# A change to a kernel

A Trainium2 kernel in raw Bass. Each change is traced through the code before it is run; then its result is given, and at the end why.

## The inputs

From the reference program:

~~~python
kernel_name = 'mk_conv_seq_d2_conv_nhwc256_4ca787'
~~~

The reference program's inputs, by name, type and shape:

~~~text
x: float32 [4, 64, 256, 256]
L0_conv_z: float32 [1, 256, 33]
L0_conv_Xw1: float32 [33, 64]
L0_conv_Xb1: float32 [64]
L0_conv_Xw2: float32 [64, 64]
L0_conv_Xb2: float32 [64]
L0_conv_Xw3: float32 [64, 64]
L0_conv_Xb3: float32 [64]
L0_conv_Xwo: float32 [64, 64]
L0_conv_Xfreq: float32 [1, 64]
L0_conv_Yw1: float32 [33, 64]
L0_conv_Yb1: float32 [64]
L0_conv_Yw2: float32 [64, 64]
L0_conv_Yb2: float32 [64]
L0_conv_Yw3: float32 [64, 64]
L0_conv_Yb3: float32 [64]
L0_conv_Ywo: float32 [64, 64]
L0_conv_Yfreq: float32 [1, 64]
L0_conv_bias: float32 [64]
L1_conv_weights: float32 [64, 256, 256]
L1_conv_gamma: float32 [64]
L1_conv_beta: float32 [64]
~~~

## The kernel

This version passes the check below. Parts that the changes do not touch are left out, as marked.

~~~python
import math
from contextlib import ExitStack
import concourse.bass as bass
import numpy as np
from concourse import mybir
F32 = mybir.dt.float32
F32R = mybir.dt.float32r
ALU = mybir.AluOpType
ACT = mybir.ActivationFunctionType
P = 128
BLOCKS = 2
SIDE = P * BLOCKS
EMB = 33
ORDER = 64
PAD = P + SIDE
BN_EPS = 1e-5
COL_ZT, COL_W1 = 0, SIDE
COL_BIAS, COL_FREQ = COL_W1 + P, COL_W1 + P + 3
COL_W2, COL_W3, COL_WO = (COL_FREQ + 1 + i * P for i in range(3))
COL_DECAY = COL_WO + P
COL_CHAN = COL_DECAY + SIDE
ROUND_MAGIC = 1.5 * 2.0 ** 23
TWO_PI_BELOW = float(np.nextafter(np.float32(2.0 * math.pi), np.float32(0.0)))
WARM_FIRST, WARM_LAYER, WARM_TOEPLITZ = 3, 3, 28
UNROLL = 8
LOAD_AHEAD = 4
LAG_T = 1
LAG_W, LAG_U, LAG_Z, LAG_RED = 2, 2, 3, 4
LAG_MEAN = 6
LAG_SPREAD, LAG_NORM = 7, 9
LAG_LOAD_XT, LAG_LOAD_T, LAG_LOAD_W, LAG_LOAD_X = 1, 3, 3, 5
LAG_STORE = LOAD_AHEAD + LAG_NORM + 1
END_STEPS = 1
class Step:
    def __init__(self, body, place):
        self.body, self.place = body, place
    def static(self):
        return isinstance(self.body, int)
    def number(self, offset=0):
        return self.body * UNROLL + (self.place + offset)
    def channel(self, offset=0):
        return self.body * (UNROLL // 2) + (self.place // 2 + offset)
    def trail(self, lag):
        return Step(self.body, self.place - lag)
    def first_of_channel(self):
        return self.place % 2 == 0
    def half(self):
        return self.place % 2
    def slot(self, n):
        return self.place % n
    def ring(self, n):
        return self.place // 2 % n
    def turn(self, n):
        return self.body * (UNROLL // (2 * n)) + (self.place // 2 // n + 1)
def run_steps(engine, pairs, fill, last_lag, stage):
    for s in range(fill):
        stage(Step(s // UNROLL, s % UNROLL))
    with engine.Fori(fill // UNROLL, pairs // UNROLL) as body:
        for place in range(UNROLL):
            stage(Step(body, place))
    for s in range(pairs, pairs + last_lag + 1):
        stage(Step(s // UNROLL, s % UNROLL))
def build(nc, x, xt, wt, params, out):
    CH, IMGS = xt.shape[0], xt.shape[2]
    PAIR = IMGS // 2
    PAIRS = CH * 2
    assert IMGS == 4 and PAIRS % UNROLL == 0
    GROUPS = IMGS * BLOCKS
    XR = 4
    NPARAM = params.shape[1]
    def active(st):
        return not st.static() or 0 <= st.number() < PAIRS
    def starts(st):
        return st.first_of_channel() and active(st)
    def ending(st, count):
        return st.static() and PAIRS - count <= st.number() < PAIRS
    def second_pair(st):
        return st.static() and st.number() == 1
    def wait(eng, sem, st, offset):
        if not st.static() or st.number(offset) > 0:
            eng.wait_ge(sem, st.number(offset))
    def wait_chan(eng, sem, st, offset):
        if not st.static() or st.channel(offset) > 0:
            eng.wait_ge(sem, st.channel(offset))
    with ExitStack() as ctx:
        def sb(name, shape, dt=F32):
            return ctx.enter_context(nc.sbuf_tensor(name, shape, dt))
        def ps(name, shape):
            return ctx.enter_context(nc.psum_tensor(name, shape, F32))
        def sem(name):
            return ctx.enter_context(nc.semaphore(name))
        pad_dram = nc.dram_tensor("filters_padded", [2, CH, PAD], F32, kind="Internal")
        par = sb("par", [P, NPARAM])
        freq_turns = sb("freq_turns", [P, 1])
        ones = sb("ones", [P, P], F32R)
        minus_half = sb("minus_half", [P, 1])
# ... lines 97 to 100 left out
        toep_whole = sb("toep_whole", [P, XR, 2, SIDE])
        toep = sb("toep", [P, 2, 2, 2, SIDE], F32R)
        uh = sb("uh", [P, 2, BLOCKS, PAIR, SIDE], F32R)
        ul = sb("ul", [P, 2, BLOCKS, PAIR, SIDE], F32R)
        z_sb = sb("z_sb", [P, XR, 2, BLOCKS, PAIR, SIDE])
# ... lines 106 to 111 left out
        products = sb("products", [P, 2, BLOCKS, PAIR, SIDE], mybir.dt.bfloat16)
        red = sb("red", [P, XR, GROUPS])
        stat = sb("stat", [P, XR, GROUPS, 6])
        mv = sb("mv", [P, XR, 2])
        dev = sb("dev", [P, XR, 1])
        moment = sb("moment", [P, XR, 1])
        to_average = sb("to_average", [P, XR, 4], F32R)
        averages = sb("averages", [P, XR, 2])
        veps = sb("veps", [P, XR, 1])
        rstd = sb("rstd", [P, XR, 1])
        gain = sb("gain", [P, XR, 1])
        spacer = sb("spacer", [P, 1])
        centred = sb("centred", [P, XR, GROUPS])
        shift0 = sb("shift0", [P, XR, GROUPS])
        shift = sb("shift", [P, XR, GROUPS])
        early = [z_sb[:, i].rearrange("p c k b w -> p (c k b w)") for i in range(XR)]
        filt = early[2][:, 0:PAD]
        arg, turns, part, hid = (early[3][:, i * SIDE:(i + 1) * SIDE] for i in range(4))
        HALVES = [slice(P * i, P * (i + 1)) for i in range(2)]
        ps_u = ps("ps_u", [P, BLOCKS, PAIR, SIDE])
        ps_z = ps("ps_z", [P, BLOCKS, PAIR, SIDE])
        ps_c = ps("ps_c", [P, BLOCKS, PAIR, SIDE])
        ps_avg = ps("ps_avg", [P, 4])
        first_landed = sem("first_landed")
        weights_landed = sem("weights_landed")
        rest_landed = sem("rest_landed")
        const_ready = sem("const_ready")
# ... lines 139 to 147 left out
        th_ready = sem("th_ready")
        tl_ready = sem("tl_ready")
# ... lines 150 to 161 left out
        bn_ready = sem("bn_ready")
        red_ready = sem("red_ready")
        shifted = sem("shifted")
        mv_ready = sem("mv_ready")
        mean_high = sem("mean_high")
        mean_in = sem("mean_in")
        averaged = sem("averaged")
        averages_ready = sem("averages_ready")
        dev_ready = sem("dev_ready")
        moment_ready = sem("moment_ready")
        moment_high = sem("moment_high")
        moment_in = sem("moment_in")
        veps_ready = sem("veps_ready")
        rstd_ready = sem("rstd_ready")
        gain_ready = sem("gain_ready")
        centred_ready = sem("centred_ready")
        shift0_ready = sem("shift0_ready")
        shift_ready = sem("shift_ready")
        norm_done = sem("norm_done")
        last_done = sem("last_done")
        stored = [sem(f"stored{h}") for h in range(2)]
        def chan_value(kind, st):
            return par[:, bass.ds(st.channel(COL_CHAN + kind * CH), 1)]
        def u_bank(us):
            return ps_c if second_pair(us) else ps_u
        block = ctx.enter_context(nc.Block())
        @block.sync
        def _(sp):
            for start, end, landed in ((0, COL_W2, first_landed), (COL_W2, COL_DECAY, weights_landed),
                                       (COL_DECAY, NPARAM, rest_landed)):
                sp.dma_start(par[:, start:end], params[:, start:end]).then_inc(landed, 16)
            def load_xt(m, slot):
                sp.dma_start(xt_sb[:, slot, :, :, :].rearrange("p b k h -> p (b k h)"),
                             xt[m, :, :, :, :].rearrange("p b k h -> p (b k h)"))\
                    .then_inc(xt_landed[slot], 16)
            def load_x(m, h, slot):
                sp.dma_start(x_sb[:, slot, :, :, :].rearrange("p k b w -> p (k b w)"),
                             x[m, :, h, :, :, :].rearrange("p k b w -> p (k b w)"))\
                    .then_inc(x_landed[slot], 16)
            def load_w(m, slot):
                sp.dma_start(w_sb[:, slot, :, :].rearrange("p k w -> p (k w)"),
                             wt[m, :, :, :].rearrange("p k w -> p (k w)"))\
                    .then_inc(w_landed[slot], 16)
            def load_toeplitz(m, slot):
                src = bass.AP(pad_dram, m * PAD + 1, [[1, P], [CH * PAD, 2], [1, SIDE]])
                sp.dma_start(toep_whole[:, slot, :, :], src).then_inc(t_landed[slot], 16)
            load_xt(0, 0)
            load_w(0, 0)
            load_xt(1, 1)
            sp.wait_ge(filt_ready, 1)
            sp.dma_start(pad_dram[:, :, :].rearrange("f c n -> (f c) n"), filt[:, :])\
                .then_inc(filt_stored, 16)
            sp.wait_ge(filt_stored, 16)
            def stage(st):
                done = st.trail(LAG_STORE)
                if active(done):
                    m, h = done.channel(), done.half()
                    normed = z_sb[:, done.ring(XR), h] if ending(done, 4) else out_sb[:, h]
                    if ending(done, 3):
                        sp.wait_ge(last_done, done.number() - (PAIRS - 3) + 1)
                    else:
                        wait(sp, norm_done, done, 1)
                    sp.dma_start(out[m, :, h, :, :, :].rearrange("p k b w -> p (k b w)"),
                                 normed.rearrange("p k b w -> p (k b w)"))\
                        .then_inc(stored[h], 16)
                ts = st.trail(LAG_LOAD_T)
                if starts(ts):
                    wait(sp, u_done, ts, -2 * XR + 2)
                    load_toeplitz(ts.channel(), ts.ring(XR))
                ws = st.trail(LAG_LOAD_W)
                if starts(ws) and not (ws.static() and ws.channel() < 1):
                    wait_chan(sp, wl_ready, ws, -1)
                    load_w(ws.channel(), ws.ring(2))
                xs = st.trail(LAG_LOAD_X)
                if active(xs):
                    wait(sp, z_ready, xs, -3)
                    load_x(xs.channel(), xs.half(), xs.slot(4))
                ts = st.trail(LAG_LOAD_XT)
                if starts(ts) and not (ts.static() and ts.channel() < 2):
                    wait(sp, u_done, ts, -2 * XR + 2)
                    load_xt(ts.channel(), ts.ring(XR))
            run_steps(sp, PAIRS, 2 * UNROLL, LAG_STORE, stage)
            for h in range(2):
                sp.wait_ge(stored[h], 16 * CH)
        @block.gpsimd
        def _(pool):
            nc.gpsimd.memset(filt[:, 0:P], 0.0).then_inc(const_ready, 1)
            nc.gpsimd.memset(ones[:, :].bitcast(F32), 1.0 / P).then_inc(const_ready, 1)
            nc.gpsimd.memset(minus_half[:, :], -0.5).then_inc(const_ready, 1)
            nc.gpsimd.memset(to_average[:, :, :].bitcast(F32), 0.0).then_inc(const_ready, 1)
            pool.wait_ge(const_ready, 4)
            def stage(st):
                co = st.trail(LAG_NORM)
                if starts(co):
                    r = co.ring(XR)
                    wait_chan(pool, veps_ready, co, 2)
                    nc.gpsimd.tensor_tensor(rstd[:, r], veps[:, r], minus_half[:, :], ALU.pow)\
                        .then_inc(rstd_ready, 1)
                    wait_chan(pool, rstd_ready, co, 1)
                    nc.gpsimd.tensor_tensor(gain[:, r], rstd[:, r], chan_value(1, co), ALU.mult)\
                        .then_inc(gain_ready, 1)
                    wait_chan(pool, averages_ready, co, 1 + ending(co, 4) + ending(co, 2))
                    nc.gpsimd.tensor_tensor(centred[:, r], red[:, r],
                                            averages[:, r, 0:1].broadcast_to([P, GROUPS]), ALU.subtract)\
                        .then_inc(centred_ready, 1)
                    wait_chan(pool, gain_ready, co, 1)
                    wait_chan(pool, centred_ready, co, 1)
                    nc.gpsimd.tensor_tensor(shift0[:, r], centred[:, r],
                                            gain[:, r].broadcast_to([P, GROUPS]), ALU.mult)\
                        .then_inc(shift0_ready, 1)
                    wait_chan(pool, shift0_ready, co, 1)
                    nc.gpsimd.tensor_tensor(shift[:, r], shift0[:, r],
                                            chan_value(2, co).broadcast_to([P, GROUPS]), ALU.add)\
                        .then_inc(shift_ready, 1)
                if active(st):
                    wait(pool, xh_ready, st, 1)
                    r, h = st.ring(XR), st.half()
                    nc.gpsimd.tensor_tensor(xl[:, st.slot(4)], xt_sb[:, r, PAIR * h:PAIR * (h + 1)],
                                            xh[:, st.slot(4)].bitcast(F32), ALU.subtract)\
                        .then_inc(xl_ready, 1)
                ws = st.trail(LAG_W)
                if starts(ws):
                    r = ws.ring(2)
                    wait_chan(pool, wh_ready, ws, 1)
                    nc.gpsimd.tensor_tensor(wl[:, r], w_sb[:, r], wh[:, r].bitcast(F32),
                                            ALU.subtract).then_inc(wl_ready, 1)
                zs = st.trail(LAG_Z)
                if active(zs) and not ending(zs, 2):
                    wait(pool, zh_ready, zs, 1)
                    r, h = zs.ring(XR), zs.half()
                    nc.gpsimd.tensor_tensor(zl[:, zs.slot(2)], z_sb[:, r, h],
                                            zh[:, zs.slot(2)].bitcast(F32), ALU.subtract)\
                        .then_inc(zl_ready, 1)
            run_steps(pool, PAIRS, 2 * UNROLL, LAG_NORM + 1, stage)
        @block.scalar
        def _(act):
            for layer in range(3):
                for i, half in enumerate(HALVES):
                    act.wait_ge(reduced, 6 * layer + 6 + i)
                    nc.scalar.activation(hid[:, half], part[:, half], ACT.Sin, scale=TWO_PI_BELOW)\
                        .then_inc(hid_ready, 1)
            def stage(st):
                if active(st):
                    r, h = st.ring(XR), st.half()
                    if h == 0:
                        act.wait_ge(xt_landed[r], st.turn(XR) * 16)
                    wait(act, u_done, st, -3)
                    nc.scalar.activation(xh[:, st.slot(4)], xt_sb[:, r, PAIR * h:PAIR * (h + 1)],
                                         ACT.Copy).then_inc(xh_ready, 1)
                ts = st.trail(LAG_T)
                if starts(ts):
                    r = ts.ring(XR)
                    act.wait_ge(t_landed[r], ts.turn(XR) * 16)
                    wait(act, y_done, ts, -2)
                    nc.scalar.activation(toep[:, ts.ring(2), :, 0], toep_whole[:, r], ACT.Copy)\
                        .then_inc(th_ready, 1)
                ws = st.trail(LAG_W)
                if starts(ws):
                    r = ws.ring(2)
                    act.wait_ge(w_landed[r], ws.turn(2) * 16)
                    wait(act, c_done, ws, -2)
                    nc.scalar.activation(wh[:, r], w_sb[:, r], ACT.Copy).then_inc(wh_ready, 1)
                us = st.trail(LAG_U)
                if active(us):
                    wait(act, u_done, us, 1)
                    wait(act, y_done, us, -1)
                    nc.scalar.activation(uh[:, us.slot(2)], u_bank(us)[:, :, :, :], ACT.Copy)\
                        .then_inc(uh_ready, 1)
                no = st.trail(LAG_NORM)
                if active(no) and not ending(no, 3):
                    if no.first_of_channel():
                        wait_chan(act, shift_ready, no, 1)
                    r, h = no.ring(XR), no.half()
                    to = out_sb[:, h]
                    if ending(no, 4):
                        to = z_sb[:, r, h]
                    elif not no.static() or no.channel() > 0:
                        act.wait_ge(stored[h], no.channel() * 16)
                    for k in range(BLOCKS):
                        for b in range(PAIR):
                            g = (h * BLOCKS + k) * PAIR + b
                            last = nc.scalar.activation(to[:, k, b], z_sb[:, r, h, k, b], ACT.Identity,
                                                        bias=shift[:, r, g:g + 1], scale=gain[:, r])
                    last.then_inc(norm_done, 1)
                zs = st.trail(LAG_Z)
                if active(zs):
                    wait(act, z_ready, zs, 1)
                    wait(act, c_done, zs, -1)
                    r, h = zs.ring(XR), zs.half()
                    nc.scalar.activation(zh[:, zs.slot(2)], z_sb[:, r, h],
                                         ACT.Copy).then_inc(zh_ready, 1)
            run_steps(act, PAIRS, 2 * UNROLL, LAG_NORM, stage)
        @block.tensor
        def _(pe):
            def mm(o, a, b, start, stop):
                return nc.tensor.matmul(o, a, b, start=start, stop=stop)
            def keep_warm(count):
                for _ in range(count):
                    mm(ps_c[:, 0], ones[:, :], ones[:, :].unsqueeze(1).broadcast_to([P, SIDE * PAIR // P, P]), True, True)
            pe.wait_ge(const_ready, 4)
            keep_warm(WARM_FIRST)
            pe.wait_ge(first_landed, 16)
            for i, half in enumerate(HALVES):
                mm(ps_u[:, i, 0, 0:P], par[0:EMB, COL_W1:COL_W1 + P],
                   par[0:EMB, COL_ZT + half.start:COL_ZT + half.stop], True, True).then_inc(layer_done, 1)
            pe.wait_ge(weights_landed, 16)
            for layer, col in enumerate((COL_W2, COL_W3, COL_WO)):
                keep_warm(WARM_LAYER)
# ... lines 370 to 375 left out
            def product_y(zs):
                wait(pe, ul_ready, zs, 1)
                wait(pe, z_ready, zs, 0)
                s, t = zs.slot(2), zs.ring(2)
                for a in range(BLOCKS):
                    for h in range(a + 1):
                        cols = slice(P * (a - h), P * (a - h + 1))
                        t_h, t_l = toep[:, t, 0, 0, cols], toep[:, t, 0, 1, cols]
                        mm(ps_z[:, a], t_h, uh[:, s, h], h == 0, False)
                        mm(ps_z[:, a], t_h, ul[:, s, h], False, False)
                        last = mm(ps_z[:, a], t_l, uh[:, s, h], False, h == a)
                last.then_inc(y_done, 1)
            def product_c(cs, bank):
                wait_chan(pe, wl_ready, cs, 1)
                wait(pe, zl_ready, cs, 1)
                s, w = cs.slot(2), cs.ring(2)
                for a in range(BLOCKS):
                    for k in range(BLOCKS):
                        w_h, w_l = wh[:, w, k, P * a:P * (a + 1)], wl[:, w, k, P * a:P * (a + 1)]
                        mm(bank[:, a], w_h, zh[:, s, k], k == 0, False)
                        mm(bank[:, a], w_h, zl[:, s, k], False, False)
                        last = mm(bank[:, a], w_l, zh[:, s, k], False, k == BLOCKS - 1)
                last.then_inc(c_done, 1)
            def average(slot):
                mm(ps_avg[:, :], ones[:, :], to_average[:, slot], True, True).then_inc(averaged, 1)
            def stage(st):
                us = st.trail(LAG_U)
                if active(us):
                    r, t = us.ring(XR), us.ring(2)
                    if us.first_of_channel():
                        wait_chan(pe, tl_ready, us, 1)
                    wait(pe, xl_ready, us, 1)
                    if not second_pair(us):
                        wait(pe, ul_ready, us, 0)
                    s = us.slot(4)
                    for h in range(BLOCKS):
                        rows = slice(P * h, P * (h + 1))
                        for b in range(PAIR):
                            o = u_bank(us)[:, h, b, :]
                            mm(o, xh[:, s, b, 0, rows], toep[:, t, 1, 0, :], True, False)
                            mm(o, xh[:, s, b, 0, rows], toep[:, t, 1, 1, :], False, False)
                            mm(o, xl[:, s, b, 0, rows], toep[:, t, 1, 0, :], False, False)
                            last = mm(o[:, P:SIDE], xt_sb[:, r, PAIR * us.half() + b, 1, rows],
                                      toep_whole[:, r, 1, 0:P], False, True)
                    last.then_inc(u_done, 1)
                zs = st.trail(LAG_Z)
                if active(zs):
                    product_y(zs)
                cs = st.trail(LAG_RED)
                if active(cs):
                    wait(pe, red_ready, cs, 0)
                    product_c(cs, ps_c)
                ms = st.trail(LAG_MEAN)
                if starts(ms):
                    wait_chan(pe, mean_in, ms, 1)
                    wait_chan(pe, moment_in, ms, 0)
                    wait_chan(pe, averages_ready, ms, 0)
                    average(ms.ring(XR))
            run_steps(pe, PAIRS, UNROLL, END_STEPS, stage)
            end = [Step(0, i) for i in range(PAIRS - 2, PAIRS)]
            product_y(end[1])
            pe.wait_ge(moment_in, CH - 2)
            pe.wait_ge(averages_ready, CH - 2)
            average((CH - 2) % XR)
            pe.wait_ge(red_ready, PAIRS - 2)
            product_c(end[0], ps_c)
            product_c(end[1], ps_u)
            for i, channel in enumerate((CH - 2, CH - 1)):
                pe.wait_ge(mean_in, channel + 1)
                pe.wait_ge(averages_ready, CH - 1 + 2 * i)
                average(channel % XR)
                pe.wait_ge(moment_in, channel + 1)
                pe.wait_ge(averages_ready, CH + 2 * i)
                average((channel + 1) % XR)
        @block.vector
        def _(dve):
            dve.wait_ge(first_landed, 16)
            nc.vector.tensor_scalar(freq_turns[:, :], par[:, COL_FREQ:COL_FREQ + 1], 1.0 / (2.0 * math.pi),
                                    None, ALU.mult).then_inc(reduced, 1)
            for layer in range(3):
                for i, half in enumerate(HALVES):
                    dve.wait_ge(layer_done, 2 * layer + 1 + i)
                    dve.wait_ge(reduced, 6 * layer + 1 + i)
                    nc.vector.tensor_scalar(arg[:, half], ps_u[:, i, 0, 0:P],
                                            par[:, COL_BIAS + layer:COL_BIAS + layer + 1],
                                            freq_turns[:, 0:1], ALU.add, ALU.mult).then_inc(reduced, 1)
                for i, half in enumerate(HALVES):
                    dve.wait_ge(reduced, 6 * layer + 2 + i)
                    nc.vector.tensor_scalar(turns[:, half], arg[:, half], ROUND_MAGIC, ROUND_MAGIC,
                                            ALU.add, ALU.subtract).then_inc(reduced, 1)
                for i, half in enumerate(HALVES):
                    dve.wait_ge(reduced, 6 * layer + 4 + i)
# ... lines 468 to 472 left out
            dve.wait_ge(rest_landed, 16)
            dve.wait_ge(const_ready, 4)
            nc.vector.tensor_tensor(filt[:, P:PAD].rearrange("p (i n) -> p i n", i=2), ps_u[:, :, 0, 0:P],
                                    par[:, COL_DECAY:COL_DECAY + SIDE].rearrange("p (i n) -> p i n", i=2),
                                    ALU.mult).then_inc(filt_ready, 1)
            def read_averages(slot):
                nc.vector.tensor_reduce(averages[:, slot].unsqueeze(2),
                                        ps_avg[:, :].rearrange("p (q h) -> p q h", h=2),
                                        mybir.AxisListType.X, ALU.add).then_inc(averages_ready, 1)
            def add_epsilon(slot):
                nc.vector.tensor_scalar(veps[:, (slot - 1) % XR], averages[:, slot, 1:2], BN_EPS, None,
                                        ALU.add).then_inc(veps_ready, 1)
            def second_moment(vs):
                r, after = vs.ring(XR), (vs.ring(XR) + 1) % XR
                nc.vector.tensor_scalar(dev[:, r], mv[:, r, 0:1], averages[:, r, 0:1], None,
                                        ALU.subtract).then_inc(dev_ready, 1)
                wait_chan(dve, dev_ready, vs, 1)
                nc.vector.scalar_tensor_tensor(out=moment[:, r], in0=dev[:, r], scalar=dev[:, r],
                                               in1=mv[:, r, 1:2], op0=ALU.mult, op1=ALU.add)\
                    .then_inc(moment_ready, 1)
                wait_chan(dve, moment_ready, vs, 1)
                nc.vector.tensor_copy(to_average[:, after, 2:3], moment[:, r]).then_inc(moment_high, 1)
                wait_chan(dve, moment_high, vs, 1)
                nc.vector.tensor_tensor(to_average[:, after, 3:4], moment[:, r],
                                        to_average[:, after, 2:3].bitcast(F32), ALU.subtract)\
                    .then_inc(moment_in, 1)
            def mean_of_partition(ms):
                r = ms.ring(XR)
                wait(dve, red_ready, ms, 2)
                wait(dve, bn_ready, ms, 2)
                means = stat[:, r].rearrange("p g (h s) -> p g h s", h=2)[:, :, :, 1]
                nc.vector.tensor_tensor(
                    means, means,
                    red[:, r].unsqueeze(2).broadcast_to([P, GROUPS, 2]),
                    ALU.add).then_inc(shifted, 1)
                wait_chan(dve, shifted, ms, 1)
                nc.vector.memset(spacer[:, :], 0.0)
                nc.vector.bn_aggr(mv[:, r], stat[:, r].rearrange("p g s -> p (g s)"))\
                    .then_inc(mv_ready, 1)
                wait_chan(dve, mv_ready, ms, 1)
                nc.vector.tensor_copy(to_average[:, r, 0:1], mv[:, r, 0:1]).then_inc(mean_high, 1)
                wait_chan(dve, mean_high, ms, 1)
                nc.vector.tensor_tensor(to_average[:, r, 1:2], mv[:, r, 0:1],
                                        to_average[:, r, 0:1].bitcast(F32), ALU.subtract)\
                    .then_inc(mean_in, 1)
            def whole_z(zs):
                r, h = zs.ring(XR), zs.half()
                dve.wait_ge(x_landed[zs.slot(4)], zs.turn(2) * 16)
                wait(dve, norm_done, zs, 1 - 2 * XR)
                wait(dve, y_done, zs, 1)
                nc.vector.scalar_tensor_tensor(
                    out=z_sb[:, r, h].rearrange("p k b w -> p (k b w)"),
                    in0=x_sb[:, zs.slot(4)].rearrange("p k b w -> p (k b w)"),
                    scalar=chan_value(0, zs), in1=ps_z[:, :, :, :].rearrange("p k b w -> p (k b w)"),
                    op0=ALU.mult, op1=ALU.add).then_inc(z_ready, 1)
            def low_z(zs):
                wait(dve, zh_ready, zs, 1)
                wait(dve, zl_ready, zs, 0)
                nc.vector.tensor_tensor(zl[:, zs.slot(2)], z_sb[:, zs.ring(XR), zs.half()],
                                        zh[:, zs.slot(2)].bitcast(F32), ALU.subtract)\
                    .then_inc(zl_ready, 1)
            def reduce_rows(cs, bank):
                r, h = cs.ring(XR), cs.half()
                wait(dve, c_done, cs, 1)
                for k in range(BLOCKS):
                    for b in range(PAIR):
                        g = (h * BLOCKS + k) * PAIR + b
                        last = nc.vector.tensor_tensor_reduce(
                            products[:, cs.slot(2), k, b], z_sb[:, r, h, k, b], bank[:, k, b],
                            1.0 / math.sqrt(SIDE), 0.0, ALU.mult, ALU.add, red[:, r, g:g + 1])
                last.then_inc(red_ready, 1)
            def statistics(zs):
                wait(dve, z_ready, zs, 1)
                r, h = zs.ring(XR), zs.half()
                for k in range(BLOCKS):
                    for b in range(PAIR):
                        last = nc.vector.bn_stats(stat[:, r, (h * BLOCKS + k) * PAIR + b],
                                                  z_sb[:, r, h, k, b])
                last.then_inc(bn_ready, 1)
            def stage(st):
                vs = st.trail(LAG_SPREAD)
                if starts(vs):
                    wait_chan(dve, averaged, vs, 1)
                    read_averages(vs.ring(XR))
                    wait_chan(dve, averages_ready, vs, 1)
                    add_epsilon(vs.ring(XR))
                    second_moment(vs)
                ts = st.trail(LAG_T)
                if starts(ts):
                    t = ts.ring(2)
                    wait_chan(dve, th_ready, ts, 1)
                    nc.vector.tensor_tensor(toep[:, t, :, 1], toep_whole[:, ts.ring(XR)],
                                            toep[:, t, :, 0].bitcast(F32), ALU.subtract)\
                        .then_inc(tl_ready, 1)
                ms = st.trail(LAG_MEAN)
                if starts(ms):
                    mean_of_partition(ms)
                us = st.trail(LAG_U)
                if active(us):
                    wait(dve, uh_ready, us, 1)
                    nc.vector.tensor_tensor(ul[:, us.slot(2)], u_bank(us)[:, :, :, :],
                                            uh[:, us.slot(2)].bitcast(F32), ALU.subtract)\
                        .then_inc(ul_ready, 1)
                zs = st.trail(LAG_Z)
                if active(zs):
                    whole_z(zs)
                cs = st.trail(LAG_RED)
                if active(cs):
                    reduce_rows(cs, ps_c)
                if active(zs) and not ending(zs, 2):
                    statistics(zs)
            run_steps(dve, PAIRS, 2 * UNROLL, END_STEPS, stage)
            end = [Step(0, i) for i in range(PAIRS - 2, PAIRS)]
            before, final = Step(0, PAIRS - 4), Step(0, PAIRS - 2)
            def next_average(count, slot):
                dve.wait_ge(averaged, count)
                read_averages(slot)
                dve.wait_ge(averages_ready, count)
            low_z(end[0])
            whole_z(end[1])
            next_average(CH - 1, before.ring(XR))
            add_epsilon(before.ring(XR))
            statistics(end[0])
            low_z(end[1])
            reduce_rows(end[0], ps_c)
            mean_of_partition(before)
            statistics(end[1])
            next_average(CH, before.ring(XR))
            second_moment(before)
            reduce_rows(end[1], ps_u)
            next_average(CH + 1, final.ring(XR))
            add_epsilon(final.ring(XR))
            mean_of_partition(final)
            next_average(CH + 2, final.ring(XR))
            second_moment(final)
            next_average(CH + 3, CH % XR)
            add_epsilon(CH % XR)
            for i in range(PAIRS - 3, PAIRS):
                r, h = i // 2 % XR, i % 2
                dve.wait_ge(shift_ready, i // 2 + 1)
                for k in range(BLOCKS):
                    for b in range(PAIR):
                        g = (h * BLOCKS + k) * PAIR + b
                        rows = z_sb[:, r, h, k, b]
                        last = nc.vector.tensor_scalar(rows, rows, gain[:, r], shift[:, r, g:g + 1],
                                                       ALU.mult, ALU.add)
                last.then_inc(last_done, 1)
def decay_rows(channels):
    t = np.linspace(0.0, 1.0, SIDE).astype(np.float32)
    deltas = np.linspace(math.log(0.01) / 1.5, math.log(0.01) / 0.3, channels).astype(np.float32)
    decay = np.exp((-t[None, :] * np.abs(deltas)[:, None]).astype(np.float32))
    return np.concatenate([decay, decay / np.float32(2 * SIDE)]).astype(np.float32)
def kernel(**inputs):
# ... lines 626 to 652 left out
    args = [nc.dram_tensor(n, v.shape, mybir.dt.from_np(v.dtype), kind="ExternalInput").ap()
            for n, v in arrays.items()]
    out = nc.dram_tensor("out", x_in.shape, F32, kind="ExternalOutput").ap()
# ... lines 656 to 660 left out
~~~

## The check

Each version is built for the chip and then run in the instruction-level simulator with its race detector on. The run must end, and the outputs must be finite and agree with the reference within bounds. A version can fail by a data race, a semaphore race, a deadlock, NaN or inf, wrong values, a read of memory that it has not written, or a refusal by the build. The simulator fills memory that was never written with NaN and refuses most reads of bytes that still belong to an earlier tile.

## Change 1, to the kernel above

~~~diff
--- before.py
+++ after.py
@@ -27,7 +27,7 @@
 LAG_T = 1
 LAG_W, LAG_U, LAG_Z, LAG_RED = 2, 2, 3, 4
 LAG_MEAN = 6
-LAG_SPREAD, LAG_NORM = 7, 9
+LAG_SPREAD, LAG_POWER, LAG_NORM = 7, 9, 10
 LAG_LOAD_XT, LAG_LOAD_T, LAG_LOAD_W, LAG_LOAD_X = 1, 3, 3, 5
 LAG_STORE = LOAD_AHEAD + LAG_NORM + 1
 END_STEPS = 1
@@ -112,17 +112,13 @@
         products = sb("products", [P, 2, BLOCKS, PAIR, SIDE], mybir.dt.bfloat16)
         red = sb("red", [P, XR, GROUPS])
         stat = sb("stat", [P, XR, GROUPS, 6])
-        mv = sb("mv", [P, XR, 2])
+        avg_in = sb("avg_in", [P, XR, 3])
+        neg_mean = sb("neg_mean", [P, XR, 1])
         dev = sb("dev", [P, XR, 1])
-        moment = sb("moment", [P, XR, 1])
-        to_average = sb("to_average", [P, XR, 4], F32R)
-        averages = sb("averages", [P, XR, 2])
         veps = sb("veps", [P, XR, 1])
         rstd = sb("rstd", [P, XR, 1])
         gain = sb("gain", [P, XR, 1])
-        spacer = sb("spacer", [P, 1])
-        centred = sb("centred", [P, XR, GROUPS])
-        shift0 = sb("shift0", [P, XR, GROUPS])
+        offset = sb("offset", [P, XR, 1])
         shift = sb("shift", [P, XR, GROUPS])
         early = [z_sb[:, i].rearrange("p c k b w -> p (c k b w)") for i in range(XR)]
         filt = early[2][:, 0:PAD]
@@ -131,7 +127,7 @@
         ps_u = ps("ps_u", [P, BLOCKS, PAIR, SIDE])
         ps_z = ps("ps_z", [P, BLOCKS, PAIR, SIDE])
         ps_c = ps("ps_c", [P, BLOCKS, PAIR, SIDE])
-        ps_avg = ps("ps_avg", [P, 4])
+        ps_avg = ps("ps_avg", [P, 2])
         first_landed = sem("first_landed")
         weights_landed = sem("weights_landed")
         rest_landed = sem("rest_landed")
@@ -162,23 +158,19 @@
         bn_ready = sem("bn_ready")
         red_ready = sem("red_ready")
         shifted = sem("shifted")
-        mv_ready = sem("mv_ready")
-        mean_high = sem("mean_high")
         mean_in = sem("mean_in")
         averaged = sem("averaged")
-        averages_ready = sem("averages_ready")
+        neg_mean_ready = sem("neg_mean_ready")
+        averages_read = sem("averages_read")
+        rstd_ready = sem("rstd_ready")
         dev_ready = sem("dev_ready")
-        moment_ready = sem("moment_ready")
-        moment_high = sem("moment_high")
         moment_in = sem("moment_in")
-        veps_ready = sem("veps_ready")
-        rstd_ready = sem("rstd_ready")
         gain_ready = sem("gain_ready")
-        centred_ready = sem("centred_ready")
-        shift0_ready = sem("shift0_ready")
+        offset_ready = sem("offset_ready")
         shift_ready = sem("shift_ready")
         norm_done = sem("norm_done")
         last_done = sem("last_done")
+        last_done_act = sem("last_done_act")
         stored = [sem(f"stored{h}") for h in range(2)]
         def chan_value(kind, st):
             return par[:, bass.ds(st.channel(COL_CHAN + kind * CH), 1)]
@@ -217,8 +209,9 @@
                 if active(done):
                     m, h = done.channel(), done.half()
                     normed = z_sb[:, done.ring(XR), h] if ending(done, 4) else out_sb[:, h]
-                    if ending(done, 3):
-                        sp.wait_ge(last_done, done.number() - (PAIRS - 3) + 1)
+                    if ending(done, 2):
+                        sp.wait_ge(last_done, done.number() - (PAIRS - 2) + 1)
+                        sp.wait_ge(last_done_act, done.number() - (PAIRS - 2) + 1)
                     else:
                         wait(sp, norm_done, done, 1)
                     sp.dma_start(out[m, :, h, :, :, :].rearrange("p k b w -> p (k b w)"),
@@ -248,31 +241,31 @@
             nc.gpsimd.memset(filt[:, 0:P], 0.0).then_inc(const_ready, 1)
             nc.gpsimd.memset(ones[:, :].bitcast(F32), 1.0 / P).then_inc(const_ready, 1)
             nc.gpsimd.memset(minus_half[:, :], -0.5).then_inc(const_ready, 1)
-            nc.gpsimd.memset(to_average[:, :, :].bitcast(F32), 0.0).then_inc(const_ready, 1)
+            nc.gpsimd.memset(avg_in[:, :, :], 0.0).then_inc(const_ready, 1)
             pool.wait_ge(const_ready, 4)
+            def inverse_deviation(vs, reads):
+                r = vs.ring(XR)
+                pool.wait_ge(averages_read, reads)
+                nc.gpsimd.tensor_tensor(rstd[:, r], veps[:, r], minus_half[:, :], ALU.pow).then_inc(rstd_ready, 1)
             def stage(st):
-                co = st.trail(LAG_NORM)
-                if starts(co):
-                    r = co.ring(XR)
-                    wait_chan(pool, veps_ready, co, 2)
-                    nc.gpsimd.tensor_tensor(rstd[:, r], veps[:, r], minus_half[:, :], ALU.pow)\
-                        .then_inc(rstd_ready, 1)
-                    wait_chan(pool, rstd_ready, co, 1)
-                    nc.gpsimd.tensor_tensor(gain[:, r], rstd[:, r], chan_value(1, co), ALU.mult)\
-                        .then_inc(gain_ready, 1)
-                    wait_chan(pool, averages_ready, co, 1 + ending(co, 4) + ending(co, 2))
-                    nc.gpsimd.tensor_tensor(centred[:, r], red[:, r],
-                                            averages[:, r, 0:1].broadcast_to([P, GROUPS]), ALU.subtract)\
-                        .then_inc(centred_ready, 1)
-                    wait_chan(pool, gain_ready, co, 1)
-                    wait_chan(pool, centred_ready, co, 1)
-                    nc.gpsimd.tensor_tensor(shift0[:, r], centred[:, r],
-                                            gain[:, r].broadcast_to([P, GROUPS]), ALU.mult)\
-                        .then_inc(shift0_ready, 1)
-                    wait_chan(pool, shift0_ready, co, 1)
-                    nc.gpsimd.tensor_tensor(shift[:, r], shift0[:, r],
-                                            chan_value(2, co).broadcast_to([P, GROUPS]), ALU.add)\
-                        .then_inc(shift_ready, 1)
+                vs = st.trail(LAG_POWER)
+                if starts(vs) and not ending(vs, 4):
+                    inverse_deviation(vs, vs.channel(2))
+                ms = st.trail(LAG_MEAN)
+                if starts(ms):
+                    r = ms.ring(XR)
+                    wait(pool, red_ready, ms, 2)
+                    wait(pool, bn_ready, ms, 2)
+                    means = stat[:, r].rearrange("p g (h s) -> p g h s", h=2)[:, :, :, 1]
+                    nc.gpsimd.tensor_tensor(means, means, red[:, r].unsqueeze(2).broadcast_to([P, GROUPS, 2]),
+                                            ALU.add).then_inc(shifted, 1)
+                ts = st.trail(LAG_T)
+                if starts(ts):
+                    t = ts.ring(2)
+                    wait_chan(pool, th_ready, ts, 1)
+                    nc.gpsimd.tensor_tensor(toep[:, t, :, 1], toep_whole[:, ts.ring(XR)],
+                                            toep[:, t, :, 0].bitcast(F32), ALU.subtract)\
+                        .then_inc(tl_ready, 1)
                 if active(st):
                     wait(pool, xh_ready, st, 1)
                     r, h = st.ring(XR), st.half()
@@ -292,7 +285,10 @@
                     nc.gpsimd.tensor_tensor(zl[:, zs.slot(2)], z_sb[:, r, h],
                                             zh[:, zs.slot(2)].bitcast(F32), ALU.subtract)\
                         .then_inc(zl_ready, 1)
-            run_steps(pool, PAIRS, 2 * UNROLL, LAG_NORM + 1, stage)
+            run_steps(pool, PAIRS, 2 * UNROLL, LAG_MEAN, stage)
+            inverse_deviation(Step(0, PAIRS - 6), CH - 1)
+            inverse_deviation(Step(0, PAIRS - 4), CH)
+            inverse_deviation(Step(0, PAIRS - 2), CH + 2)
         @block.scalar
         def _(act):
             for layer in range(3):
@@ -328,7 +324,12 @@
                     nc.scalar.activation(uh[:, us.slot(2)], u_bank(us)[:, :, :, :], ACT.Copy)\
                         .then_inc(uh_ready, 1)
                 no = st.trail(LAG_NORM)
-                if active(no) and not ending(no, 3):
+                if starts(no) and not ending(no, 2):
+                    r = no.ring(XR)
+                    wait_chan(act, offset_ready, no, 1)
+                    nc.scalar.activation(shift[:, r], red[:, r], ACT.Identity, bias=offset[:, r],
+                                         scale=gain[:, r]).then_inc(shift_ready, 1)
+                if active(no) and not ending(no, 2):
                     if no.first_of_channel():
                         wait_chan(act, shift_ready, no, 1)
                     r, h = no.ring(XR), no.half()
@@ -351,6 +352,13 @@
                     nc.scalar.activation(zh[:, zs.slot(2)], z_sb[:, r, h],
                                          ACT.Copy).then_inc(zh_ready, 1)
             run_steps(act, PAIRS, 2 * UNROLL, LAG_NORM, stage)
+            act.wait_ge(shift_ready, CH)
+            for i in range(PAIRS - 2, PAIRS):
+                r, h = i // 2 % XR, i % 2
+                rows = z_sb[:, r, h, BLOCKS - 1, PAIR - 1]
+                g = (h * BLOCKS + BLOCKS - 1) * PAIR + PAIR - 1
+                nc.scalar.activation(rows, rows, ACT.Identity, bias=shift[:, r, g:g + 1],
+                                     scale=gain[:, r]).then_inc(last_done_act, 1)
         @block.tensor
         def _(pe):
             def mm(o, a, b, start, stop):
@@ -397,7 +405,8 @@
                         last = mm(bank[:, a], w_l, zh[:, s, k], False, k == BLOCKS - 1)
                 last.then_inc(c_done, 1)
             def average(slot):
-                mm(ps_avg[:, :], ones[:, :], to_average[:, slot], True, True).then_inc(averaged, 1)
+                mm(ps_avg[:, :], ones[:, :].bitcast(F32), avg_in[:, slot, 0:2], True, True)\
+                    .then_inc(averaged, 1)
             def stage(st):
                 us = st.trail(LAG_U)
                 if active(us):
@@ -429,24 +438,28 @@
                 if starts(ms):
                     wait_chan(pe, mean_in, ms, 1)
                     wait_chan(pe, moment_in, ms, 0)
-                    wait_chan(pe, averages_ready, ms, 0)
+                    wait_chan(pe, averages_read, ms, 0)
                     average(ms.ring(XR))
             run_steps(pe, PAIRS, UNROLL, END_STEPS, stage)
             end = [Step(0, i) for i in range(PAIRS - 2, PAIRS)]
+            before, final = CH - 2, CH - 1
             product_y(end[1])
-            pe.wait_ge(moment_in, CH - 2)
-            pe.wait_ge(averages_ready, CH - 2)
-            average((CH - 2) % XR)
             pe.wait_ge(red_ready, PAIRS - 2)
             product_c(end[0], ps_c)
+            pe.wait_ge(mean_in, before + 1)
+            pe.wait_ge(moment_in, before)
+            pe.wait_ge(averages_read, before)
+            average(before % XR)
             product_c(end[1], ps_u)
-            for i, channel in enumerate((CH - 2, CH - 1)):
-                pe.wait_ge(mean_in, channel + 1)
-                pe.wait_ge(averages_ready, CH - 1 + 2 * i)
-                average(channel % XR)
-                pe.wait_ge(moment_in, channel + 1)
-                pe.wait_ge(averages_ready, CH + 2 * i)
-                average((channel + 1) % XR)
+            pe.wait_ge(moment_in, before + 1)
+            pe.wait_ge(averages_read, before + 1)
+            average(final % XR)
+            pe.wait_ge(mean_in, final + 1)
+            pe.wait_ge(averages_read, final + 1)
+            average(final % XR)
+            pe.wait_ge(moment_in, final + 1)
+            pe.wait_ge(averages_read, final + 2)
+            average((final + 1) % XR)
         @block.vector
         def _(dve):
             dve.wait_ge(first_landed, 16)
@@ -475,45 +488,32 @@
             nc.vector.tensor_tensor(filt[:, P:PAD].rearrange("p (i n) -> p i n", i=2), ps_u[:, :, 0, 0:P],
                                     par[:, COL_DECAY:COL_DECAY + SIDE].rearrange("p (i n) -> p i n", i=2),
                                     ALU.mult).then_inc(filt_ready, 1)
-            def read_averages(slot):
-                nc.vector.tensor_reduce(averages[:, slot].unsqueeze(2),
-                                        ps_avg[:, :].rearrange("p (q h) -> p q h", h=2),
-                                        mybir.AxisListType.X, ALU.add).then_inc(averages_ready, 1)
-            def add_epsilon(slot):
-                nc.vector.tensor_scalar(veps[:, (slot - 1) % XR], averages[:, slot, 1:2], BN_EPS, None,
-                                        ALU.add).then_inc(veps_ready, 1)
+            def read_mean(vs):
+                nc.vector.tensor_scalar(neg_mean[:, vs.ring(XR)], ps_avg[:, 1:2], -1.0, None, ALU.mult)\
+                    .then_inc(neg_mean_ready, 1)
+            def variance(vs):
+                nc.vector.tensor_scalar(veps[:, vs.ring(XR)], ps_avg[:, 0:1], BN_EPS, None, ALU.add)\
+                    .then_inc(averages_read, 1)
             def second_moment(vs):
                 r, after = vs.ring(XR), (vs.ring(XR) + 1) % XR
-                nc.vector.tensor_scalar(dev[:, r], mv[:, r, 0:1], averages[:, r, 0:1], None,
-                                        ALU.subtract).then_inc(dev_ready, 1)
+                wait_chan(dve, neg_mean_ready, vs, 1)
+                nc.vector.tensor_scalar(dev[:, r], avg_in[:, r, 1:2], neg_mean[:, r], None, ALU.add)\
+                    .then_inc(dev_ready, 1)
                 wait_chan(dve, dev_ready, vs, 1)
-                nc.vector.scalar_tensor_tensor(out=moment[:, r], in0=dev[:, r], scalar=dev[:, r],
-                                               in1=mv[:, r, 1:2], op0=ALU.mult, op1=ALU.add)\
-                    .then_inc(moment_ready, 1)
-                wait_chan(dve, moment_ready, vs, 1)
-                nc.vector.tensor_copy(to_average[:, after, 2:3], moment[:, r]).then_inc(moment_high, 1)
-                wait_chan(dve, moment_high, vs, 1)
-                nc.vector.tensor_tensor(to_average[:, after, 3:4], moment[:, r],
-                                        to_average[:, after, 2:3].bitcast(F32), ALU.subtract)\
-                    .then_inc(moment_in, 1)
+                nc.vector.tensor_scalar(avg_in[:, after, 0:1], dev[:, r], dev[:, r], avg_in[:, r, 2:3],
+                                        ALU.mult, ALU.add).then_inc(moment_in, 1)
+            def gain_and_offset(vs):
+                r = vs.ring(XR)
+                wait_chan(dve, rstd_ready, vs, 1)
+                nc.vector.tensor_scalar(gain[:, r], rstd[:, r], chan_value(1, vs), None, ALU.mult)\
+                    .then_inc(gain_ready, 1)
+                wait_chan(dve, gain_ready, vs, 1)
+                nc.vector.tensor_scalar(offset[:, r], neg_mean[:, r], gain[:, r], chan_value(2, vs),
+                                        ALU.mult, ALU.add).then_inc(offset_ready, 1)
             def mean_of_partition(ms):
                 r = ms.ring(XR)
-                wait(dve, red_ready, ms, 2)
-                wait(dve, bn_ready, ms, 2)
-                means = stat[:, r].rearrange("p g (h s) -> p g h s", h=2)[:, :, :, 1]
-                nc.vector.tensor_tensor(
-                    means, means,
-                    red[:, r].unsqueeze(2).broadcast_to([P, GROUPS, 2]),
-                    ALU.add).then_inc(shifted, 1)
                 wait_chan(dve, shifted, ms, 1)
-                nc.vector.memset(spacer[:, :], 0.0)
-                nc.vector.bn_aggr(mv[:, r], stat[:, r].rearrange("p g s -> p (g s)"))\
-                    .then_inc(mv_ready, 1)
-                wait_chan(dve, mv_ready, ms, 1)
-                nc.vector.tensor_copy(to_average[:, r, 0:1], mv[:, r, 0:1]).then_inc(mean_high, 1)
-                wait_chan(dve, mean_high, ms, 1)
-                nc.vector.tensor_tensor(to_average[:, r, 1:2], mv[:, r, 0:1],
-                                        to_average[:, r, 0:1].bitcast(F32), ALU.subtract)\
+                nc.vector.bn_aggr(avg_in[:, r, 1:3], stat[:, r].rearrange("p g s -> p (g s)"))\
                     .then_inc(mean_in, 1)
             def whole_z(zs):
                 r, h = zs.ring(XR), zs.half()
@@ -553,17 +553,12 @@
                 vs = st.trail(LAG_SPREAD)
                 if starts(vs):
                     wait_chan(dve, averaged, vs, 1)
-                    read_averages(vs.ring(XR))
-                    wait_chan(dve, averages_ready, vs, 1)
-                    add_epsilon(vs.ring(XR))
+                    read_mean(vs)
+                    variance(vs.trail(2))
                     second_moment(vs)
-                ts = st.trail(LAG_T)
-                if starts(ts):
-                    t = ts.ring(2)
-                    wait_chan(dve, th_ready, ts, 1)
-                    nc.vector.tensor_tensor(toep[:, t, :, 1], toep_whole[:, ts.ring(XR)],
-                                            toep[:, t, :, 0].bitcast(F32), ALU.subtract)\
-                        .then_inc(tl_ready, 1)
+                gs = st.trail(LAG_NORM)
+                if starts(gs):
+                    gain_and_offset(gs)
                 ms = st.trail(LAG_MEAN)
                 if starts(ms):
                     mean_of_partition(ms)
@@ -584,34 +579,39 @@
             run_steps(dve, PAIRS, 2 * UNROLL, END_STEPS, stage)
             end = [Step(0, i) for i in range(PAIRS - 2, PAIRS)]
             before, final = Step(0, PAIRS - 4), Step(0, PAIRS - 2)
-            def next_average(count, slot):
-                dve.wait_ge(averaged, count)
-                read_averages(slot)
-                dve.wait_ge(averages_ready, count)
             low_z(end[0])
             whole_z(end[1])
-            next_average(CH - 1, before.ring(XR))
-            add_epsilon(before.ring(XR))
+            gain_and_offset(Step(0, PAIRS - 8))
+            mean_of_partition(before)
             statistics(end[0])
             low_z(end[1])
             reduce_rows(end[0], ps_c)
-            mean_of_partition(before)
+            dve.wait_ge(averaged, CH - 1)
+            read_mean(before)
+            variance(before.trail(2))
+            second_moment(before)
             statistics(end[1])
-            next_average(CH, before.ring(XR))
-            second_moment(before)
+            gain_and_offset(before.trail(2))
+            dve.wait_ge(averaged, CH)
+            variance(before)
             reduce_rows(end[1], ps_u)
-            next_average(CH + 1, final.ring(XR))
-            add_epsilon(final.ring(XR))
+            gain_and_offset(before)
             mean_of_partition(final)
-            next_average(CH + 2, final.ring(XR))
+            dve.wait_ge(averaged, CH + 1)
+            read_mean(final)
+            variance(final)
             second_moment(final)
-            next_average(CH + 3, CH % XR)
-            add_epsilon(CH % XR)
-            for i in range(PAIRS - 3, PAIRS):
-                r, h = i // 2 % XR, i % 2
-                dve.wait_ge(shift_ready, i // 2 + 1)
+            dve.wait_ge(averaged, CH + 2)
+            variance(final)
+            gain_and_offset(final)
+            r = final.ring(XR)
+            dve.wait_ge(offset_ready, CH)
+            nc.vector.tensor_scalar(shift[:, r], red[:, r], gain[:, r], offset[:, r], ALU.mult, ALU.add)\
+                .then_inc(shift_ready, 1)
+            dve.wait_ge(shift_ready, CH)
+            for h in range(2):
                 for k in range(BLOCKS):
-                    for b in range(PAIR):
+                    for b in range(PAIR - (k == BLOCKS - 1)):
                         g = (h * BLOCKS + k) * PAIR + b
                         rows = z_sb[:, r, h, k, b]
                         last = nc.vector.tensor_scalar(rows, rows, gain[:, r], shift[:, r, g:g + 1],
~~~

### Trace

1. Hunks in order.
 - Constants: LAG_POWER = 9, LAG_NORM = 10, so LAG_STORE = 15.
 - Buffers: `avg_in`, `neg_mean` and `offset` replace `mv`, `moment`, `to_average`, `averages`, `centred`, `shift0`; `ps_avg` narrows to two columns.
 - Semaphores: `averages_read`, `neg_mean_ready`, `offset_ready` and `last_done_act` are new.
 - sync: the last two pairs wait on `last_done` and `last_done_act`.
 - gpsimd: takes over the power, the shifted means and the low Toeplitz part; three `inverse_deviation` calls follow a loop whose last lag is now LAG_MEAN.
 - scalar: computes `shift`, and normalises one row group of each of the last two pairs.
 - tensor: an fp32 average over `avg_in[:, slot, 0:2]`, and a reordered tail.
 - vector: new statistics helpers, `gain_and_offset`, and a reordered tail.

2. Do the lags still fit the fill of 16? sync runs static steps 0..15, and at step 15 `done` is pair 0. The first looped step, 16, gives pair 1. The others trail by at most 10. `run_steps(sp, ...)` ends at PAIRS+15, which is pair PAIRS-1. Closed by `2 * UNROLL`.

3. Can the longer LAG_NORM block `whole_z`? At vector step s it handles pair s-3 and waits `norm_done` ≥ s-10, meaning pair s-11. Scalar norms pair s-11 at its step s-1, ahead of the `zh` part of that step. For an even pair the needed `offset` comes from the vector's `gs` at step s-1, already passed. The chain goes forward, with no cycle.

4. Low Toeplitz part on gpsimd. It waits `th_ready` for channel m. Scalar reached that increment after `wait(act, y_done, ts, -2)`, so pairs through 2m-3 have been through product_y, and channel m-2, the previous user of `toep[:, t]`, is finished. `toep_whole` is reloaded only after `u_done`, and tensor's u product waited `tl_ready`, so the gpsimd read is covered as well.

5. Shifted means on gpsimd. It waits `red_ready` and `bn_ready` for both pairs of the channel, and vector waits `shifted` before `bn_aggr`. `red` in the slot is overwritten for channel c+4 only after `whole_z` of pair 2c+8 waited `norm_done` ≥ 2c+1, which scalar signals after its own `wait_chan(act, shift_ready, ...)`. Both reads are ordered before the overwrite.

6. Averages. `variance(vs.trail(2))` runs once per spread step: after channel c, `averages_read` = c+1. For c = 0 it writes `veps` slot ring(-2) = 3 from the zeroed moment column, a finite value. Power for channel c waits c+2, reached at vector step 2c+9, and runs at gpsimd step 2c+9. `gain_and_offset` follows at step 2c+10 and waits `rstd_ready` ≥ c+1. In steady state one power per channel gives exactly that count. The next `average` waits `mean_in`, `moment_in` and `averages_read`, so `ps_avg` is not overwritten while being read.

7. Operands. `avg_in` is F32, and `ones[:, :].bitcast(F32)` matches it. Each vector instruction has at most one PSUM tensor input, and two pointer scalars share F32. gpsimd touches only SBUF. `avg_in` is zeroed under `const_ready`, which tensor waits for to reach 4 before any product and vector waits for before its loop.

8. gpsimd tail. How many times is each channel's power issued? The stage condition is `starts(vs) and not ending(vs, 4)`. The tail of `run_steps(pool, PAIRS, 2 * UNROLL, LAG_MEAN, stage)` runs s = PAIRS .. PAIRS+6.
 - s = PAIRS+1: vs number PAIRS-8, channel CH-4, issued.
 - s = PAIRS+3: vs number PAIRS-6, channel CH-3. `ending(vs, 4)` needs PAIRS-4 <= number, which is false for PAIRS-6. So it is issued, waiting `averages_read` ≥ CH-1.
 - s = PAIRS+5: number PAIRS-4, ending, skipped.
 After the loop comes `inverse_deviation(Step(0, PAIRS - 6), CH - 1)`, which issues channel CH-3 a second time. Then CH-2 and CH-1. The stage has issued channels 0..CH-3, that is CH-2 increments of `rstd_ready`. The repeat makes CH-1, the power of CH-2 makes CH, the power of CH-1 makes CH+1.

9. What does vector wait for? `gain_and_offset(before)` is channel CH-2, with `wait_chan(dve, rstd_ready, vs, 1)` asking for CH-1. That value comes from the repeat for CH-3, not from the power of CH-2. `gain_and_offset(final)` asks for CH, supplied by the power of CH-2. Each read of `rstd[:, r]` is therefore one write too early.

10. Does another wait order the CH-2 read after its write? On vector, before `gain_and_offset(before)`: `averaged` ≥ CH, `variance(before)` raising `averages_read` to CH, and `reduce_rows(end[1], ps_u)`, which waits `c_done`. None comes from the gpsimd power of CH-2. That power itself waits `averages_read` ≥ CH, so it can start only after `variance(before)`. gpsimd also passes step PAIRS+4 first, where `wait(pool, red_ready, ms, 2)` asks for all PAIRS, supplied by `reduce_rows(end[1])`. Its following order is `shifted`, the repeat for CH-3, then the power of CH-2. When the repeat completes, vector's wait is met and it may read slot (CH-2) % 4 while gpsimd writes it. No semaphore separates the two accesses.

11. Does the repeat itself collide on slot (CH-3) % 4? Vector's gain for CH-3 precedes `reduce_rows(end[1])`, whose `red_ready` gpsimd waited for, so that rewrite is ordered and writes the same value. The final channel has the same fault as CH-2: its `rstd` is read at count CH while the power that writes it raises the count to CH+1.

12. Could the tail deadlock first? gpsimd's step PAIRS+3 wait for CH-1 is met by `variance(before.trail(2))`. That follows `mean_of_partition(before)`, fed by `shifted` from gpsimd step PAIRS+2. The repeat's wait is already met. Step PAIRS+4 needs `red_ready` = PAIRS, and vector reaches it after `gain_and_offset(before.trail(2))`, whose count CH-2 comes from step PAIRS+3. Tensor's two remaining averages wait for `mean_in`, `moment_in` and `averages_read` in vector's tail order. No cycle is found. Too many increments, rather than too few, cannot hang a ≥ wait.

13. Other readings of the fault. All `rstd_ready` increments come from gpsimd alone, in a fixed sequence, so a semaphore race is the lesser description. Stale `rstd` from channel CH-6 would also give wrong values in channel CH-2, but the unordered read and write come before any comparison of outputs.

14. Weighing. The steady state holds. The tail issues the power of channel CH-3 twice, so vector reads `rstd` for the last two channels with no order against the gpsimd writes. This follows from fixed counts on every schedule. The forecast is that the race detector reports a data race on `rstd`, with wrong values as the alternative had no detector been on.

Verdict before the run: it fails with a data race (chance of passing: 4 in 100).

### Result

The version failed with a data race.

~~~text
RaceCondition: Single-core race (core 0)
READ(rstd) without proper synchronization with prior op WRITE(rstd) which is Pool instruction #519, but this READ is only synchronized with Pool instructions through #518.
Prior Instruction I-644 :  PL TensorTensor wait:S[averages_read]>=64 out=[dt.float32@rstd_set+2:[[4, 128], [1, 1]]] in=[dt.float32@veps_set+2:[[4, 128], [1, 1]], dt.float32@minus_half_set:[[1, 128], [1, 1]]] op=AluOpType.pow  update:S[rstd_ready]++1
Current Instruction I-2698 : DVE TensorScalarPtr wait:S[rstd_ready]>=63 out=[dt.float32@gain_set+2:[[4, 128], [1, 1]]] in=[dt.float32@rstd_set+2:[[4, 128], [1, 1]], dt.float32@par_set+1154:[[1220, 128], [1, 1]]] op0=AluOpType.mult reverse0=False op1=AluOpType.bypass reverse1=False apply_transpose=False is_tensor_scalar_addr=False is_scalar_tensor_tensor=False is_tensor_tensor_scan=False negate_second_output=False  update:S[gain_ready]++1
~~~

## Trying a fix

Steps 8 to 10: the repeated channel CH-3 power supplies the DVE's rstd_ready 63; Pool instruction #519, waiting averages_read 64, is unordered. The repeat must go. Another tail slip: the DVE's shift_ready increment can stand in for ScalarE's CH-1st, so it must wait for that.

~~~diff
--- before.py
+++ after.py
@@ -287,5 +287,4 @@
                         .then_inc(zl_ready, 1)
             run_steps(pool, PAIRS, 2 * UNROLL, LAG_MEAN, stage)
-            inverse_deviation(Step(0, PAIRS - 6), CH - 1)
             inverse_deviation(Step(0, PAIRS - 4), CH)
             inverse_deviation(Step(0, PAIRS - 2), CH + 2)
@@ -606,4 +605,5 @@
             gain_and_offset(final)
             r = final.ring(XR)
+            dve.wait_ge(shift_ready, CH - 1)
             dve.wait_ge(offset_ready, CH)
             nc.vector.tensor_scalar(shift[:, r], red[:, r], gain[:, r], offset[:, r], ALU.mult, ALU.add)\
~~~

Each channel now raises `rstd_ready` once, so counts CH-1 and CH cover the last two powers. The added wait needs only ScalarE's shift for CH-2, which rests on `offset_ready` CH-1, already supplied, so no cycle appears. The tail's `averages_read` counts end at CH+2 as the final power asks. What remains is the unrun end of the tail and the numerical bounds of the fp32 averages, a modest risk. Chance of passing: 87 in 100.

The patched version passed the check.

The run confirms that both edits together pass; the `shift_ready` wait was not tested alone, and the patched version was not run on a chip. Dropping the repeat cures the reported fault. The added wait gives up only the freedom of the vector's last shift to precede scalar's for CH-2. The forecast's "needs only ScalarE's shift for CH-2" is too narrow: scalar's earlier norms also wait, some on `stored[h]`. No further place to mend shows.

## Why change 1 failed

The deciding rule is in the code: the wait `wait_chan(dve, rstd_ready, vs, 1)`, which asks for c+1 at channel c, names that channel's write only while each channel up to it adds exactly one increment. Before the change the Pool stage issued each power once and itself waited `rstd_ready` before the gain.

The second slip has its own rule: an increment that a wait did not count, and that can stand in for one that it did, must be ordered after that wait or after the increments it counted.

A chip could be harmed: the Trainium skill's architecture overview says engines run in parallel and synchronize only through semaphores, so Vector may read the old `rstd`.

The trace in hindsight. Steps 8 to 10 decided it, with the right slot, counts and pair. Two side statements do not hold and do not touch the verdict. Step 1 says that gpsimd takes over the power, but the first kernel already ran `ALU.pow` on gpsimd. Step 2 says that sync's step PAIRS+15 is pair PAIRS-1, but with a lag of 15 it is pair PAIRS, which is inactive; pair PAIRS-1 is stored at step PAIRS+14. The results settle that step 12's possible deadlock does not come before the race, nor in the patched version. Step 11's second fault, the last channel's `rstd` read at count CH, follows from the same arithmetic but was not reported; in the patched version that channel's power makes CH. Step 13 considered only `rstd_ready`: in the failing version scalar and vector both increment `shift_ready`, and nothing orders vector's increment after scalar's for CH-2 or the wait on it. The patched version adds that order, but no run showed the slip itself.

To carry over. When a loop's tail length changes and explicit calls follow it, list which items the tail still issues and count the semaphore increments per item. A repeated item lets each later wait on that count pass one write early, unless the wait's count allows for the repeat. Where two engines increment one semaphore, check at each wait that an increment it did not count cannot stand in for one that it did.
